# Sync-engine queue rewritten as one unrolled static schedule that also issues the DMA transposes formerly issued by ScalarE

A Trainium2 kernel in raw Bass, reviewed for correctness before it was run.

## The reference

~~~python
import numpy as np
import jax
import jax.numpy as jnp
def _softmax(x, axis=-1):
    return jax.nn.softmax(x, axis=axis)
def _gelu(x):
    return jax.nn.gelu(x, approximate=True)
def _silu(x):
    return jax.nn.silu(x)
def _sigmoid(x):
    return jax.nn.sigmoid(x)
def _layernorm(x, axis=-1, eps=1e-05):
    m = jnp.mean(x, axis=axis, keepdims=True)
    v = jnp.var(x, axis=axis, keepdims=True)
    return (x - m) / jnp.sqrt(v + eps)
def _scatter_add(tgt, idx, src, axis=0):
    return tgt.at[idx].add(src)
def _segment_sum(src, seg, n):
    return jax.ops.segment_sum(src, seg, n)
kernel_name = 'mk_adaln_ffn_d1_seqx_r4_cd39a7'
def setup_inputs(seed: int=0):
    np.random.seed(seed)
    _w = jnp.asarray
    def _rec_inputs():
        import jax
        import jax.numpy as jnp
        _rk = jax.random.key(seed)
        x = -7.109e-05 + 0.9999 * jax.random.normal(jax.random.fold_in(_rk, 1), (64, 64, 512), jnp.float32)
        _lenS = 64 - jax.random.randint(jax.random.fold_in(_rk, 7), (64,), 0, max(1, 64 // 4) + 1, jnp.int32)
        _lenS2 = 64 - jax.random.randint(jax.random.fold_in(_rk, 8), (64,), 0, max(1, 64 // 4) + 1, jnp.int32)
        itok_B_1_198 = jax.random.randint(jax.random.fold_in(_rk, 11), (64,), 1, 199, jnp.int32)
        return (x, itok_B_1_198)
    x, itok_B_1_198 = _rec_inputs()
    def _L0_cond_setup():
        import jax, jax.numpy as jnp
        import numpy as np
        B, C, T = (128, 64, 512)
        S, D = (200, 64)
        key = jax.random.key(seed)
        k1, k2, k3 = jax.random.split(key, 3)
        x = jax.random.normal(k1, (B, C, T), dtype=jnp.float32)
        conditions = jax.random.randint(k2, (B,), 0, S, dtype=jnp.int64)
        weights = jax.random.normal(k3, (S, C, D), dtype=jnp.float32) / jnp.sqrt(jnp.float32(C))
        return {'x': x, 'conditions': conditions, 'weights': weights}
    _L0_cond_all = _L0_cond_setup()
    _L0_cond_in = {k: v for k, v in _L0_cond_all.items() if k in ('weights',)}
    del _L0_cond_all
    def _L0_ffn_setup():
        import jax, jax.numpy as jnp
        import numpy as np
        ACT_BITS = 8
        HIDDEN = 512
        INTERMEDIATE = 1024
        EPS = 1e-05
        def fwht(x):
            shape = x.shape
            n = shape[-1]
            x = x.reshape(-1, n)
            h = 1
            while h < n:
                x = x.reshape(-1, n // (2 * h), 2, h)
                a, b = (x[:, :, 0, :], x[:, :, 1, :])
                x = jnp.stack((a + b, a - b), axis=2).reshape(-1, n)
                h *= 2
            return (x * (1.0 / np.sqrt(n))).reshape(shape)
        def _ste(x, q):
            return x + jax.lax.stop_gradient(q - x)
        def act_quant(x, bits):
            qb = float(2 ** (bits - 1) - 1)
            scale = qb / jnp.clip(jnp.max(jnp.abs(x), axis=-1, keepdims=True), EPS, None)
            q = jnp.clip(jnp.round(x * scale), -qb, qb) / scale
            return _ste(x, q)
        def weight_quant(w):
            scale = jnp.clip(jnp.mean(jnp.abs(w)), EPS, None)
            q = jnp.clip(jnp.round(w / scale), -1.0, 1.0) * scale
            return _ste(w, q)
        def hbitlinear(x, w, bits):
            xq = act_quant(fwht(x), bits)
            wq = weight_quant(w)
            return jnp.einsum('bsd,fd->bsf', xq, wq)
        key = jax.random.key(seed)
        k1, k2, k3 = jax.random.split(key, 3)
        hidden_states = jax.random.normal(k1, (4, 1024, HIDDEN), dtype=jnp.float32)
        w_up = jax.random.normal(k2, (INTERMEDIATE, HIDDEN), dtype=jnp.float32) * 0.02
        w_down = jax.random.normal(k3, (HIDDEN, INTERMEDIATE), dtype=jnp.float32) * 0.02
        return {'hidden_states': hidden_states, 'w_up': w_up, 'w_down': w_down}
    _L0_ffn_all = _L0_ffn_setup()
    _L0_ffn_in = {k: v for k, v in _L0_ffn_all.items() if k in ('w_up', 'w_down')}
    del _L0_ffn_all
    return {'x': x, 'itok_B_1_198': itok_B_1_198, 'L0_cond_weights': _L0_cond_in['weights'], 'L0_ffn_w_up': _L0_ffn_in['w_up'], 'L0_ffn_w_down': _L0_ffn_in['w_down']}
def reference(x, itok_B_1_198, L0_cond_weights, L0_ffn_w_up, L0_ffn_w_down):
    import jax
    import jax.numpy as jnp
    def _L0_cond_ref(x, conditions, weights):
        import jax, jax.numpy as jnp
        import numpy as np
        B, C, T = (128, 64, 512)
        S, D = (200, 64)
        w = weights[conditions]
        return jnp.einsum('bct,bcd->bdt', x, w)
    def _L0_ffn_ref(hidden_states, w_up, w_down):
        import jax, jax.numpy as jnp
        import numpy as np
        ACT_BITS = 8
        HIDDEN = 512
        INTERMEDIATE = 1024
        EPS = 1e-05
        def fwht(x):
            shape = x.shape
            n = shape[-1]
            x = x.reshape(-1, n)
            h = 1
            while h < n:
                x = x.reshape(-1, n // (2 * h), 2, h)
                a, b = (x[:, :, 0, :], x[:, :, 1, :])
                x = jnp.stack((a + b, a - b), axis=2).reshape(-1, n)
                h *= 2
            return (x * (1.0 / np.sqrt(n))).reshape(shape)
        def _ste(x, q):
            return x + jax.lax.stop_gradient(q - x)
        def act_quant(x, bits):
            qb = float(2 ** (bits - 1) - 1)
            scale = qb / jnp.clip(jnp.max(jnp.abs(x), axis=-1, keepdims=True), EPS, None)
            q = jnp.clip(jnp.round(x * scale), -qb, qb) / scale
            return _ste(x, q)
        def weight_quant(w):
            scale = jnp.clip(jnp.mean(jnp.abs(w)), EPS, None)
            q = jnp.clip(jnp.round(w / scale), -1.0, 1.0) * scale
            return _ste(w, q)
        def hbitlinear(x, w, bits):
            xq = act_quant(fwht(x), bits)
            wq = weight_quant(w)
            return jnp.einsum('bsd,fd->bsf', xq, wq)
        h = hbitlinear(hidden_states, w_up, ACT_BITS)
        h = jnp.square(jax.nn.relu(h))
        return hbitlinear(h, w_down, ACT_BITS)
    x = x + _L0_ffn_ref(_L0_cond_ref(x, itok_B_1_198, L0_cond_weights), L0_ffn_w_up, L0_ffn_w_down)
    return x
_drawn_inputs = setup_inputs
def setup_inputs(seed=0):
    import zlib
    import numpy as np
    out = dict(_drawn_inputs(seed))
    spreads = {}
    factors = {}
    for name, (base, spread) in spreads.items():
        noise = np.random.default_rng([zlib.crc32(name.encode()), seed]).standard_normal(out[name].shape)
        drawn = base * np.exp(spread * noise) if base else spread * noise
        out[name] = jnp.asarray(drawn.astype(out[name].dtype))
    for name, factor in factors.items():
        out[name] = (out[name] * factor).astype(out[name].dtype)
    return out
~~~

## The kernel before

This version passed the check below.

~~~python
import numpy as np
import concourse.bass as bass
from concourse import mybir
from contextlib import ExitStack
FP32 = mybir.dt.float32
FP32R = mybir.dt.float32r
BF16 = mybir.dt.bfloat16
INT16 = mybir.dt.int16
INT32 = mybir.dt.int32
ALU = mybir.AluOpType
ACT = mybir.ActivationFunctionType
AX = mybir.AxisListType
P = 128
B, C, T = 64, 64, 512
F = 1024
PAIRS = B // 2
KP = 2
TOK = KP * P
TILES = PAIRS // KP
TC = T // P
FC = F // P
S_SETS = 200
EPS = 1e-5
QB = 127.0
NORM_T = float(np.float32(1.0 / np.sqrt(T)))
NORM_F = 1.0 / 32.0
BIAS16 = 16384
RINT = float(3 << 22) + BIAS16
W_ELEMS = F * T
WQ = W_ELEMS // P // 4
FLOOR_ROOT = float(np.sqrt(EPS / NORM_F))
LOADED = 16 * 2 * KP
XLOADED = 16
W_PAIRS = PAIRS - 20
SPLIT = W_PAIRS // (2 * KP)
AHEAD = SPLIT + 2
def ffn_kernel(nc, x, cond, w_cond, w_up, w_down, had, out):
    x_v = x.rearrange("(j two) c t -> (two c) j t", two=2)
    out_v = out.rearrange("(j two) c t -> (two c) j t", two=2)
    w_up_v = w_up.rearrange("(a p) t -> p a t", p=P)
    w_down_v = w_down.rearrange("(q p) f -> p q f", p=P)
    ctx = ExitStack()
    with ctx:
        def sb(name, shape, dt):
            return ctx.enter_context(nc.sbuf_tensor(name, shape, dt))
        def pb(name, shape, dt):
            return ctx.enter_context(nc.psum_tensor(name, shape, dt))
        def sem(name):
            return ctx.enter_context(nc.semaphore(name))
        x_all = sb("x_all", [P, PAIRS, T], FP32)
        w_diag = sb("w_diag", [P, PAIRS, P], FP32)
        cond_sb = sb("cond_sb", [1, B], INT32)
        had_r = sb("had_r", [P, 2, 256], FP32R)
        ident = sb("ident", [P, P], BF16)
        ones = sb("ones", [P, P], FP32)
        w_upT = sb("w_upT", [P, TC, F], BF16)
        w_downT = sb("w_downT", [P, FC, T], BF16)
        x_half = [sb(f"x_half{h}", [P, KP, 256], FP32) for h in range(2)]
        y_hi = [sb(f"y_hi{i}", [P, TC, TOK], FP32R) for i in range(2)]
        y_lo = [sb(f"y_lo{i}", [P, TC, TOK], FP32R) for i in range(2)]
        z_rint = [sb(f"z_rint{k}", [P, T], FP32) for k in range(KP)]
        zq = [sb(f"zq{k}", [P, T], BF16) for k in range(KP)]
        zqT = [sb(f"zqT{i}", [P, TC, TOK], BF16) for i in range(2)]
        g = [sb(f"g{i}", [P, FC, TOK], FP32) for i in range(2)]
        g2 = sb("g2", [P, 2, 4, TOK], FP32)
        p4 = [gi[:, :, :].rearrange("p (h l a) n -> p h l (a n)", h=2, l=2) for gi in g]
        p_hi = [sb(f"p_hi{i}", [P, FC, TOK], FP32R) for i in range(2)]
        p_lo = [sb(f"p_lo{i}", [P, FC, TOK], FP32R) for i in range(2)]
        u_rint = sb("u_rint", [P, F], FP32)
        uq = [sb(f"uq{k}", [P, F], BF16) for k in range(KP)]
        uqT = [[sb(f"uqT{i}{k}", [P, FC, P], BF16) for k in range(KP)] for i in range(2)]
        out_sb = [sb(f"out_sb{k}", [P, T], FP32) for k in range(KP)]
        z_max = sb("z_max", [P, KP], FP32)
        z_col = sb("z_col", [P, 2, KP], FP32)
        z_kept = sb("z_kept", [P, TILES, 2 * KP], FP32)
        z_now = sb("z_now", [P, 2, KP], FP32)
        up_unit = sb("up_unit", [P, 2, KP], FP32)
        kappa = sb("kappa", [P, 2, KP], FP32)
        out_unit = sb("out_unit", [P, KP], FP32)
        u_max = sb("u_max", [P, KP], FP32)
        u_abs = sb("u_abs", [P, KP], FP32)
        u_mul = sb("u_mul", [P, KP], FP32)
        u_deq = sb("u_deq", [P, KP], FP32)
        w_abs = sb("w_abs", [P, 2, 2], FP32)
        w_scale = sb("w_scale", [P, 2], FP32)
        w_inv = sb("w_inv", [P, 2], FP32)
        up_scale = sb("up_scale", [P, 2], FP32)
        down_scale = sb("down_scale", [P, 1], FP32)
        w_junk = x_all[:, W_PAIRS:W_PAIRS + 2, :].rearrange("p j t -> p (j t)").bitcast(BF16)
        had_f = x_all[:, W_PAIRS + 2, :].rearrange("p (i n) -> p i n", i=2)
        w_raw = [x_all[:, W_PAIRS + 4 + 8 * n:W_PAIRS + 12 + 8 * n, :].rearrange("p j t -> p (j t)")
                 for n in range(2)]
        y_ps = pb("y_ps", [P, 2, TOK], FP32)
        z_ps = pb("z_ps", [P, T], FP32)
        h_ps = [pb(f"h_ps{i}", [P, 2, TOK], FP32) for i in range(2)]
        u_ps = pb("u_ps", [P, F], FP32)
        o_ps = [pb(f"o_ps{k}", [P, T], FP32) for k in range(KP)]
        w_ps = [u_ps[:, i * T:(i + 1) * T].bitcast(BF16) for i in range(2)]
        def sems(name, n):
            return [sem(f"{name}{i}") for i in range(n)]
        s_cond = sem("cond_loaded")
        s_x = sems("x_loaded", 2)
        s_wc = sems("w_cond_loaded", 2)
        s_had = sem("had_loaded")
        s_wraw = [sems("w_up_loaded", 2), sems("w_down_loaded", 2)]
        s_store = sems("out_stored", KP)
        s_zero = sem("w_diag_zeroed")
        s_const = sem("constants_ready")
        s_ident = sem("ident_ready")
        s_hr = sem("had_r_ready")
        s_wabs = [sems("w_up_abs", 2), sems("w_down_abs", 2)]
        s_wsum = sems("w_sum_ready", 2)
        s_wscale = sems("w_scale_ready", 2)
        s_winv = sems("w_inv_ready", 2)
        s_upnorm = sem("up_norm_ready")
        s_upinv = sem("up_norm_inverted")
        s_cols = sem("scale_columns_ready")
        s_wrint = sems("w_rint_ready", 2)
        s_wclip = sems("w_clip_ready", 2)
        s_wturn = sems("w_turned", 2)
        s_wT = sems("wT_ready", 2)
        s_turn = sem("turn_may_start")
        s_xh = sems("x_half_ready", 2)
        s_y = sems("y_ready", 2)
        s_yhi = sems("y_hi_ready", 2)
        s_ylo = sems("y_lo_ready", 2)
        s_z = sems("z_ready", KP)
        s_zmax = sems("z_max_ready", KP)
        s_zabs = sems("z_abs_ready", KP)
        s_zmul = sems("z_mul_ready", KP)
        s_zr = sems("z_rint_ready", KP)
        s_zq = sems("zq_ready", KP)
        s_zqT = sems("zqT_ready", KP)
        s_kept = sem("z_kept_ready")
        s_now = sem("z_now_ready")
        s_unit = sem("up_unit_ready")
        s_kappa = sem("kappa_ready")
        s_outunit = sem("out_unit_ready")
        s_h = sems("h_ready", 4)
        s_r = sems("relu_ready", 4)
        s_g = sems("g_ready", 2)
        s_g2 = sem("g2_ready")
        s_p4 = sem("p4_ready")
        s_phi = sems("p_hi_ready", KP)
        s_plo = sems("p_lo_ready", KP)
        s_u = sems("u_ready", KP)
        s_umax = sems("u_max_ready", KP)
        s_uabs = sems("u_abs_ready", KP)
        s_umul = sems("u_mul_ready", KP)
        s_udeq = sems("u_deq_ready", KP)
        s_ur = sems("u_rint_ready", KP)
        s_uq = sems("uq_ready", KP)
        s_uqT = sems("uqT_ready", KP)
        s_o = sems("o_ready", KP)
        s_out = sems("out_ready", KP)
        block = ctx.enter_context(nc.Block())
        def after(eng, semaphore, count):
            if isinstance(count, int) and count <= 0:
                return
            eng.wait_ge(semaphore, count)
        def value(eng, count):
            return count if isinstance(count, int) else eng.snap(count)
        def run_steps(eng, step, lags):
            def once_in(s):
                def once(when, stage, *args):
                    if s == when:
                        stage(*args)
                return once
            def stages_of(half, par, s):
                def run(stage, lag, *args):
                    if s is not None and not 0 <= s - lag < TILES:
                        return
                    q, r = divmod(par - lag, 2)
                    stage(2 * (half + q) + r, half + q, r, *args)
                return run
            first = (lags + 3) // 2 * 2
            for s in range(first):
                step(stages_of(s // 2, s % 2, s), once_in(s))
            with eng.Fori(first // 2, TILES // 2) as half:
                step(stages_of(half, 0, None), once_in(None))
                step(stages_of(half, 1, None), once_in(None))
            for s in range(TILES, TILES + lags):
                step(stages_of(s // 2, s % 2, s), once_in(s))
        @block.sync
        def _(sp):
            sp.dma_start(cond_sb[:, :], cond.rearrange("(o b) -> o b", o=1)).then_inc(s_cond, 16)
            def load_x(half, par):
                pair = sp.snap((2 * half + par) * KP)
                if not isinstance(half, int):
                    before = sp.snap(XLOADED * half)
                    sp.wait_ge(s_x[par], before)
                    sp.wait_ge(s_zero, 1)
                elif half:
                    sp.wait_ge(s_x[par], XLOADED * half)
                sp.dma_start(x_all[:, bass.ds(pair, KP), :],
                             x_v[:, bass.ds(pair, KP), :]).then_inc(s_x[par], XLOADED)
            def gather_w(half, par):
                pair = sp.snap((2 * half + par) * KP)
                before = LOADED * half if isinstance(half, int) else sp.snap(LOADED * half)
                after(sp, s_wc[par], before)
                sp.wait_ge(s_zero, 1)
                sp.wait_ge(s_cond, 16)
                for n in range(2 * KP):
                    row = sp.value_load(cond_sb[0:1, bass.ds(2 * pair + n, 1)],
                                        min_val=0, max_val=S_SETS - 1)
                    lo = C * (n % 2)
                    sp.dma_start(
                        w_diag[lo:lo + C, bass.ds(pair + n // 2, 1), lo:lo + C],
                        w_cond[bass.ds(row, 1), :, :].rearrange("s c d -> c s d"),
                    ).then_inc(s_wc[par], 16)
            def load_weight(n, h):
                view = (w_up_v, w_down_v)[n]
                rows = view.shape[1] // 2
                sp.dma_start(w_raw[n][:, 2 * WQ * h:2 * WQ * (h + 1)].rearrange("p (a n) -> p a n", a=rows),
                             view[:, h * rows:(h + 1) * rows, :]).then_inc(s_wraw[n][h], 16)
            def store(half, par):
                for k in range(KP):
                    done = sp.snap(2 * half + par + 1)
                    pair = sp.snap(KP * (2 * half + par) + k)
                    sp.wait_ge(s_out[k], done)
                    sp.wait_ge(s_zero, 1)
                    sp.dma_start(out_v[:, bass.ds(pair, 1), :],
                                 out_sb[k][:, :].rearrange("p (o t) -> p o t", o=1)).then_inc(s_store[k], 16)
            load_x(0, 0)
            sp.dma_start(had_f, had).then_inc(s_had, 16)
            load_weight(0, 0)
            gather_w(0, 0)
            load_weight(0, 1)
            load_x(0, 1)
            gather_w(0, 1)
            load_weight(1, 0)
            load_weight(1, 1)
            for half in range(1, SPLIT):
                for par in range(2):
                    load_x(half, par)
                    gather_w(half, par)
            sp.wait_ge(s_hr, 1)
            sp.wait_ge(s_wturn[0], 4)
            sp.wait_ge(s_wturn[1], 4)
            with sp.Fori(SPLIT, AHEAD) as half:
                for par in range(2):
                    load_x(half, par)
                    gather_w(half, par)
            with sp.Fori(0, TILES // 2 - AHEAD) as half:
                for par in range(2):
                    load_x(half + AHEAD, par)
                    gather_w(half + AHEAD, par)
                    store(half, par)
            with sp.Fori(TILES // 2 - AHEAD, TILES // 2) as half:
                for par in range(2):
                    store(half, par)
            for k in range(KP):
                sp.wait_ge(s_store[k], 16 * TILES)
        @block.gpsimd
        def _(pool):
            nc.gpsimd.memset(w_diag[:, :, :], 0.0).then_inc(s_zero, 1)
            nc.gpsimd.memset(ones[:, :], 1.0).then_inc(s_const, 1)
            nc.gpsimd.memset(ident[:, :], 0.0).then_inc(s_const, 1)
            pool.wait_ge(s_const, 2)
            nc.gpsimd.affine_select(out=ident[:, :], in_=ident[:, :], compare_op=ALU.not_equal, fill=1.0,
                                    base=0, pattern=[[-1, P]], channel_multiplier=1).then_inc(s_ident, 1)
            def x_outer(t, half, par, h):
                loaded, before = value(pool, XLOADED * (half + 1)), value(pool, t)
                pool.wait_ge(s_ident, 1)
                pool.wait_ge(s_x[par], loaded)
                after(pool, s_y[h], before)
                xt = x_all[:, bass.ds(t * KP, KP), :].rearrange("p j (h n) -> p j h n", h=2)
                nc.gpsimd.tensor_tensor(x_half[h][:, :, :], xt[:, :, 0, :], xt[:, :, 1, :],
                                        (ALU.add, ALU.subtract)[h]).then_inc(s_xh[h], 1)
            def keep_z(t, half, par):
                pool.wait_ge(s_zmul[0], t + 1)
                pool.wait_ge(s_zmul[1], t + 1)
                nc.gpsimd.tensor_copy(z_kept[:, bass.ds(t, 1), :].rearrange("p o n -> p (o n)"),
                                      z_col[:, :, :].rearrange("p w k -> p (w k)")).then_inc(s_kept, 1)
            def token_units(t, half, par):
                pool.wait_ge(s_kept, t + 1)
                nc.gpsimd.tensor_copy(z_now[:, :, :].rearrange("p w k -> p (w k)"),
                                      z_kept[:, bass.ds(t, 1), :].rearrange("p o n -> p (o n)")).then_inc(s_now, 1)
                for w in range(2):
                    pool.wait_ge(s_cols, 3)
                    pool.wait_ge(s_now, t + 1)
                    nc.gpsimd.tensor_scalar(up_unit[:, w, :], z_now[:, w, :], up_scale[:, w:w + 1], None,
                                            ALU.mult).then_inc(s_unit, 1)
                pool.wait_ge(s_unit, 2 * t + 2)
                for k in range(KP):
                    after(pool, s_udeq[k], t)
                nc.gpsimd.tensor_tensor(kappa[:, :, :], up_unit[:, :, :], up_unit[:, :, :], ALU.mult)\
                    .then_inc(s_kappa, 1)
                pool.wait_ge(s_cols, 3)
                pool.wait_ge(s_kappa, t + 1)
                nc.gpsimd.tensor_scalar(out_unit[:, :], kappa[:, 0, :], down_scale[:, 0:1], None, ALU.mult)\
                    .then_inc(s_outunit, 1)
            def p_low_pool(t, half, par, k):
                pool.wait_ge(s_phi[k], t + 1)
                after(pool, s_u[k], t - 1)
                i = slice(k * P, (k + 1) * P)
                nc.gpsimd.tensor_tensor(p_lo[par][:, :, i], g[par][:, :, i], p_hi[par][:, :, i].bitcast(FP32),
                                        ALU.subtract).then_inc(s_plo[k], 1)
            def u_unscale(t, half, par, k):
                pool.wait_ge(s_outunit, t + 1)
                pool.wait_ge(s_uabs[k], t + 1)
                after(pool, s_out[k], t)
                nc.gpsimd.tensor_tensor(u_deq[:, k:k + 1], u_abs[:, k:k + 1], out_unit[:, k:k + 1], ALU.mult)\
                    .then_inc(s_udeq[k], 1)
            def step(run, once):
                run(keep_z, 3)
                run(token_units, 6)
                run(x_outer, 0, 0)
                run(p_low_pool, 5, 0)
                run(p_low_pool, 5, 1)
                run(u_unscale, 6, 1)
                run(x_outer, 0, 1)
                run(u_unscale, 6, 0)
            run_steps(pool, step, 6)
        @block.scalar
        def _(act):
            def weight_abs(n):
                act.wait_ge(s_wraw[n][1], 16)
                if n == 1:
                    act.wait_ge(s_wabs[0][1], 1)
                nc.scalar.activation(w_junk, w_raw[n][:, 2 * WQ:4 * WQ], ACT.Abs,
                                     accum_out=w_abs[:, n, 1:2]).then_inc(s_wabs[n][1], 1)
            def weight_rint(n, u):
                act.wait_ge(s_winv[n], 1)
                part = w_raw[n][:, u * WQ:(u + 1) * WQ]
                nc.scalar.activation(part, part, ACT.Copy, scale=w_inv[:, n:n + 1], bias=RINT)\
                    .then_inc(s_wrint[n], 1)
            def y_high(t, half, par, h):
                act.wait_ge(s_y[h], t + 1)
                after(act, s_z[0], t - 1)
                after(act, s_z[1], t - 1)
                nc.scalar.activation(y_hi[par][:, 2 * h:2 * h + 2, :], y_ps[:, :, :], ACT.Copy)\
                    .then_inc(s_yhi[h], 1)
            def quant_z(t, half, par, k):
                act.wait_ge(s_zmul[k], t + 1)
                after(act, s_zq[k], t)
                nc.scalar.activation(z_rint[k][:, :], z_ps[:, :], ACT.Copy, scale=z_col[:, 1, k:k + 1],
                                     bias=RINT).then_inc(s_zr[k], 1)
            def turn_z(t, half, par, k):
                for u in range(4):
                    after(act, s_h[u], t - 1)
                act.wait_ge(s_zq[k], t + 1)
                act.sem_inc(s_turn, 1)
                act.dma_start(zqT[par][:, :, k * P:(k + 1) * P], zq[k][:, :], transpose=True)\
                    .then_inc(s_zqT[k], 16)
            def relu(t, half, par, u):
                act.wait_ge(s_h[u], t + 1)
                after(act, s_plo[0], t - 1)
                after(act, s_plo[1], t - 1)
                nc.scalar.activation(g[par][:, 2 * u:2 * u + 2, :], h_ps[u % 2][:, :, :], ACT.Relu)\
                    .then_inc(s_r[u], 1)
            def square(t, half, par, v):
                act.wait_ge(s_r[2 * v], t + 1)
                act.wait_ge(s_r[2 * v + 1], t + 1)
                part = g[par][:, 4 * v:4 * v + 4, :]
                nc.scalar.activation(part, part, ACT.Square).then_inc(s_g[v], 1)
            def p_high(t, half, par, k):
                act.wait_ge(s_p4, 2 * t + 2)
                after(act, s_u[k], t - 1)
                i = slice(k * P, (k + 1) * P)
                nc.scalar.activation(p_hi[par][:, :, i], g[par][:, :, i], ACT.Copy).then_inc(s_phi[k], 1)
            def quant_u(t, half, par, k):
                act.wait_ge(s_umul[k], t + 1)
                if k == 0:
                    after(act, s_uq[1], t)
                else:
                    act.wait_ge(s_uq[0], t + 1)
                nc.scalar.activation(u_rint[:, :], u_ps[:, :], ACT.Copy, scale=u_mul[:, k:k + 1],
                                     bias=RINT).then_inc(s_ur[k], 1)
            def cast_u_act(t, half, par, k):
                act.wait_ge(s_ur[k], t + 1)
                after(act, s_uqT[k], 16 * t)
                nc.scalar.activation(uq[k][:, :], u_rint[:, :], ACT.Copy, bias=-RINT).then_inc(s_uq[k], 1)
            def turn_u(t, half, par, k):
                after(act, s_o[k], t - 1)
                act.wait_ge(s_uq[k], t + 1)
                act.sem_inc(s_turn, 1)
                act.dma_start(uqT[par][k][:, :, :], uq[k][:, :], transpose=True).then_inc(s_uqT[k], 16)
            def step(run, once):
                run(y_high, 0, 0)
                once(2, weight_rint, 1, 1)
                once(1, weight_rint, 0, 2)
                once(1, weight_rint, 0, 3)
                once(0, weight_abs, 0)
                run(relu, 3, 0)
                run(relu, 3, 1)
                run(square, 3, 0)
                run(turn_z, 2, 1)
                run(relu, 3, 2)
                once(1, weight_abs, 1)
                run(quant_z, 1, 0)
                run(quant_u, 5, 0)
                run(turn_u, 6, 1)
                run(y_high, 0, 1)
                run(relu, 3, 3)
                once(1, weight_rint, 1, 0)
                run(p_high, 4, 0)
                run(square, 3, 1)
                run(turn_u, 5, 0)
                once(0, weight_rint, 0, 0)
                once(0, weight_rint, 0, 1)
                once(2, weight_rint, 1, 2)
                run(p_high, 4, 1)
                run(turn_z, 1, 0)
                once(2, weight_rint, 1, 3)
                run(quant_z, 1, 1)
                run(quant_u, 5, 1)
            run_steps(act, step, 6)
        @block.tensor
        def _(pe):
            def weight_sum(n):
                for h in range(2):
                    pe.wait_ge(s_wabs[n][h], 1)
                    mm = nc.tensor.matmul(o_ps[0][:, n:n + 1], ones[:, :], w_abs[:, n, h:h + 1],
                                          start=(h == 0), stop=(h == 1))
                mm.then_inc(s_wsum[n], 1)
            def weight_turn(n, u):
                pe.wait_ge(s_wclip[n], u + 1)
                after(pe, s_wT[n], u - 1)
                if n == 1 and u < 2:
                    pe.wait_ge(s_wT[0], u + 3)
                low = w_raw[n][:, u * WQ:(u + 1) * WQ].bitcast(BF16).rearrange("p (n two) -> p n two", two=2)
                for i in range(8):
                    mm = nc.tensor.transpose(w_ps[u % 2][:, i * P:(i + 1) * P],
                                             low[:, i * P:(i + 1) * P, 0], ident[:, :])
                mm.then_inc(s_wturn[n], 1)
            def project(t, half, par, h):
                pe.wait_ge(s_xh[h], t + 1)
                pe.wait_ge(s_wc[par], LOADED * (half + 1))
                if h == 0:
                    after(pe, s_ylo[1], t)
                else:
                    pe.wait_ge(s_ylo[0], t + 1)
                for l in range(2):
                    for j in range(KP):
                        mm = nc.tensor.matmul(y_ps[:, l, j * P:(j + 1) * P], x_half[h][:, j, l * P:(l + 1) * P],
                                              w_diag[:, bass.ds(t * KP + j, 1), :].rearrange("p o n -> p (o n)"),
                                              start=True, stop=True)
                mm.then_inc(s_y[h], 1)
            def had_z(t, half, par, k):
                pe.wait_ge(s_ylo[0], t + 1)
                pe.wait_ge(s_ylo[1], t + 1)
                if k == 0:
                    after(pe, s_zr[1], t)
                else:
                    pe.wait_ge(s_zr[0], t + 1)
                for blk in range(2):
                    for i in range(2):
                        for part in (y_hi, y_lo):
                            mm = nc.tensor.matmul(z_ps[:, blk * 256:(blk + 1) * 256],
                                                  part[par][:, 2 * blk + i, k * P:(k + 1) * P], had_r[:, i, :],
                                                  start=(i == 0 and part is y_hi),
                                                  stop=(i == 1 and part is y_lo))
                mm.then_inc(s_z[k], 1)
            def up(t, half, par, u):
                pe.wait_ge(s_zqT[0], 16 * t + 16)
                pe.wait_ge(s_zqT[1], 16 * t + 16)
                if isinstance(t, int) and t == 0:
                    pe.wait_ge(s_wT[0], u + 1)
                if u < 2:
                    after(pe, s_r[u + 2], t)
                else:
                    pe.wait_ge(s_r[u - 2], t + 1)
                for i in range(2):
                    f = 2 * u + i
                    for q in range(TC):
                        mm = nc.tensor.matmul(h_ps[u % 2][:, i, :], w_upT[:, q, f * P:(f + 1) * P],
                                              zqT[par][:, q, :], start=(q == 0), stop=(q == TC - 1))
                mm.then_inc(s_h[u], 1)
            def had_u(t, half, par, k):
                pe.wait_ge(s_plo[k], t + 1)
                if isinstance(t, int) and t == 0 and k == 0:
                    pe.wait_ge(s_wT[1], 4)
                if k == 0:
                    after(pe, s_ur[1], t)
                else:
                    pe.wait_ge(s_ur[0], t + 1)
                for blk in range(4):
                    for i in range(2):
                        for part in (p_hi, p_lo):
                            mm = nc.tensor.matmul(u_ps[:, blk * 256:(blk + 1) * 256],
                                                  part[par][:, 2 * blk + i, k * P:(k + 1) * P], had_r[:, i, :],
                                                  start=(i == 0 and part is p_hi),
                                                  stop=(i == 1 and part is p_lo))
                mm.then_inc(s_u[k], 1)
            def down(t, half, par, k):
                pe.wait_ge(s_uqT[k], 16 * t + 16)
                after(pe, s_out[k], t)
                for m in range(FC):
                    mm = nc.tensor.matmul(o_ps[k][:, :], uqT[par][k][:, m, :], w_downT[:, m, :],
                                          start=(m == 0), stop=(m == FC - 1))
                mm.then_inc(s_o[k], 1)
            pe.wait_ge(s_ident, 1)
            pe.wait_ge(s_hr, 1)
            pe.wait_ge(s_const, 2)
            def step(run, once):
                run(up, 3, 1)
                run(down, 7, 1)
                once(5, weight_turn, 1, 2)
                once(5, weight_turn, 1, 3)
                once(1, weight_sum, 0)
                run(project, 0, 0)
                run(up, 3, 0)
                once(1, weight_turn, 0, 0)
                run(had_z, 1, 0)
                once(3, weight_turn, 1, 0)
                run(had_u, 5, 0)
                run(up, 3, 2)
                run(down, 6, 0)
                once(4, weight_turn, 1, 1)
                run(project, 0, 1)
                once(2, weight_turn, 0, 2)
                once(1, weight_turn, 0, 1)
                once(1, weight_sum, 1)
                run(up, 3, 3)
                run(had_u, 5, 1)
                once(2, weight_turn, 0, 3)
                run(had_z, 1, 1)
            run_steps(pe, step, 7)
        @block.vector
        def _(dve):
            def weight_abs(n):
                dve.wait_ge(s_wraw[n][0], 16)
                nc.vector.tensor_reduce(w_abs[:, n, 0:1], w_raw[n][:, 0:2 * WQ], AX.X, ALU.add,
                                        apply_absolute_value=True).then_inc(s_wabs[n][0], 1)
            def weight_scale(n):
                dve.wait_ge(s_wsum[n], 1)
                nc.vector.tensor_scalar(w_scale[:, n:n + 1], o_ps[0][:, n:n + 1], 1.0 / W_ELEMS, EPS,
                                        ALU.mult, ALU.max).then_inc(s_wscale[n], 1)
                dve.wait_ge(s_wscale[n], 1)
                nc.vector.reciprocal(w_inv[:, n:n + 1], w_scale[:, n:n + 1]).then_inc(s_winv[n], 1)
                if n == 0:
                    nc.vector.tensor_scalar(up_scale[:, 0:1], w_scale[:, 0:1], NORM_T, None, ALU.mult)\
                        .then_inc(s_cols, 1)
                    dve.wait_ge(s_winv[0], 1)
                    nc.vector.tensor_scalar(up_scale[:, 1:2], w_inv[:, 0:1], FLOOR_ROOT / NORM_T, None, ALU.mult)\
                        .then_inc(s_cols, 1)
                else:
                    nc.vector.tensor_scalar(down_scale[:, :], w_scale[:, 1:2], NORM_F, None, ALU.mult)\
                        .then_inc(s_cols, 1)
            def weight_clip(n, u):
                dve.wait_ge(s_wrint[n], u + 1)
                part = w_raw[n][:, u * WQ:(u + 1) * WQ]
                nc.vector.tensor_scalar(part, part, RINT + 1.0, RINT - 1.0, ALU.min, ALU.max)\
                    .then_inc(s_wclip[n], 1)
            def weight_evac(n, u):
                dve.wait_ge(s_wturn[n], u + 1)
                src = w_ps[u % 2].bitcast(INT16)
                if n == 0:
                    src = src.rearrange("p (a q n) -> p a q n", a=2, q=TC)
                    dst = w_upT[:, :, 2 * u * P:(2 * u + 2) * P].rearrange("p q (a n) -> p a q n", a=2)
                else:
                    src = src.rearrange("p (m n) -> p m n", m=FC)
                    dst = w_downT[:, :, u * P:(u + 1) * P]
                nc.vector.tensor_scalar(dst, src, float(-BIAS16), None, ALU.add).then_inc(s_wT[n], 1)
            def y_low(t, half, par, h):
                dve.wait_ge(s_yhi[h], t + 1)
                after(dve, s_z[0], t - 1)
                after(dve, s_z[1], t - 1)
                i = slice(2 * h, 2 * h + 2)
                nc.vector.tensor_tensor(y_lo[par][:, i, :], y_ps[:, :, :], y_hi[par][:, i, :].bitcast(FP32),
                                        ALU.subtract).then_inc(s_ylo[h], 1)
            def z_absmax(t, half, par, k):
                dve.wait_ge(s_z[k], t + 1)
                nc.vector.tensor_reduce(z_max[:, k:k + 1], z_ps[:, :], AX.X, ALU.max,
                                        apply_absolute_value=True).then_inc(s_zmax[k], 1)
            def z_floor(t, half, par, k):
                dve.wait_ge(s_zmax[k], t + 1)
                after(dve, s_kept, t)
                nc.vector.tensor_scalar(z_col[:, 0, k:k + 1], z_max[:, k:k + 1], EPS / NORM_T, 1.0 / QB,
                                        ALU.max, ALU.mult).then_inc(s_zabs[k], 1)
            def z_invert(t, half, par, k):
                dve.wait_ge(s_zabs[k], t + 1)
                after(dve, s_zr[k], t)
                nc.vector.reciprocal(z_col[:, 1, k:k + 1], z_col[:, 0, k:k + 1]).then_inc(s_zmul[k], 1)
            def g_outer(t, half, par, n):
                dve.wait_ge(s_g[0], t + 1)
                dve.wait_ge(s_g[1], t + 1)
                after(dve, s_p4, 2 * t)
                nc.vector.tensor_tensor(g2[:, n, :, :], g[par][:, 0:4, :], g[par][:, 4:8, :],
                                        (ALU.add, ALU.subtract)[n]).then_inc(s_g2, 1)
            def g_inner(t, half, par, n):
                dve.wait_ge(s_g2, 2 * t + 2)
                nc.vector.tensor_tensor(p4[par][:, :, n, :],
                                        g2[:, :, 0:2, :].rearrange("p h a n -> p h (a n)"),
                                        g2[:, :, 2:4, :].rearrange("p h a n -> p h (a n)"),
                                        (ALU.add, ALU.subtract)[n]).then_inc(s_p4, 1)
            def p_low(t, half, par, k):
                dve.wait_ge(s_phi[k], t + 1)
                after(dve, s_u[k], t - 1)
                i = slice(k * P, (k + 1) * P)
                nc.vector.tensor_tensor(p_lo[par][:, :, i], g[par][:, :, i], p_hi[par][:, :, i].bitcast(FP32),
                                        ALU.subtract).then_inc(s_plo[k], 1)
            def u_absmax(t, half, par, k):
                dve.wait_ge(s_u[k], t + 1)
                nc.vector.tensor_reduce(u_max[:, k:k + 1], u_ps[:, :], AX.X, ALU.max,
                                        apply_absolute_value=True).then_inc(s_umax[k], 1)
            def u_floor(t, half, par, k):
                dve.wait_ge(s_umax[k], t + 1)
                dve.wait_ge(s_kappa, t + 1)
                after(dve, s_udeq[k], t)
                nc.vector.tensor_scalar(u_abs[:, k:k + 1], u_max[:, k:k + 1], kappa[:, 1, k:k + 1], 1.0 / QB,
                                        ALU.max, ALU.mult).then_inc(s_uabs[k], 1)
            def u_invert(t, half, par, k):
                dve.wait_ge(s_uabs[k], t + 1)
                after(dve, s_ur[k], t)
                nc.vector.reciprocal(u_mul[:, k:k + 1], u_abs[:, k:k + 1]).then_inc(s_umul[k], 1)
            def cast_z(t, half, par, k):
                dve.wait_ge(s_zr[k], t + 1)
                after(dve, s_zqT[k], 16 * t)
                nc.vector.tensor_scalar(zq[k][:, :], z_rint[k][:, :], -RINT, None, ALU.add)\
                    .then_inc(s_zq[k], 1)
            def cast_u(t, half, par, k):
                dve.wait_ge(s_ur[k], t + 1)
                after(dve, s_uqT[k], 16 * t)
                nc.vector.tensor_scalar(uq[k][:, :], u_rint[:, :], -RINT, None, ALU.add).then_inc(s_uq[k], 1)
            def residual(t, half, par, k):
                dve.wait_ge(s_o[k], t + 1)
                dve.wait_ge(s_udeq[k], t + 1)
                after(dve, s_store[k], 16 * t)
                nc.vector.scalar_tensor_tensor(
                    out=out_sb[k][:, :], in0=o_ps[k][:, :], scalar=u_deq[:, k:k + 1],
                    in1=x_all[:, bass.ds(t * KP + k, 1), :].rearrange("p o t -> p (o t)"),
                    op0=ALU.mult, op1=ALU.add).then_inc(s_out[k], 1)
            dve.wait_ge(s_had, 16)
            nc.vector.tensor_copy(had_r[:, :, :], had_f[:, :, :]).then_inc(s_hr, 1)
            def step(run, once):
                run(g_inner, 5, 0)
                once(2, weight_evac, 0, 0)
                once(5, weight_evac, 1, 1)
                once(1, weight_abs, 0)
                once(1, weight_scale, 0)
                run(cast_u, 6, 0)
                once(4, weight_clip, 1, 3)
                once(2, weight_scale, 1)
                run(cast_z, 2, 0)
                once(3, weight_clip, 1, 0)
                run(y_low, 1, 1)
                run(u_absmax, 6, 1)
                run(z_absmax, 2, 1)
                run(u_floor, 6, 1)
                once(5, weight_evac, 1, 2)
                run(z_floor, 2, 1)
                run(u_invert, 6, 1)
                once(5, weight_evac, 1, 3)
                run(residual, 7, 0)
                run(z_invert, 2, 1)
                run(g_outer, 4, 0)
                once(2, weight_evac, 0, 1)
                run(residual, 7, 1)
                once(3, weight_evac, 0, 2)
                run(g_outer, 4, 1)
                once(1, weight_clip, 0, 0)
                once(1, weight_abs, 1)
                once(3, weight_clip, 1, 1)
                once(3, weight_evac, 0, 3)
                run(cast_z, 2, 1)
                run(y_low, 0, 0)
                run(z_absmax, 1, 0)
                run(cast_u, 6, 1)
                once(1, weight_clip, 0, 1)
                once(3, weight_clip, 1, 2)
                run(z_floor, 1, 0)
                run(u_absmax, 5, 0)
                once(1, weight_clip, 0, 2)
                run(z_invert, 1, 0)
                run(u_floor, 5, 0)
                once(2, weight_clip, 0, 3)
                run(u_invert, 5, 0)
                run(g_inner, 4, 1)
                once(3, weight_evac, 1, 0)
            run_steps(dve, step, 7)
def hadamard(n):
    h = np.ones((1, 1), np.float32)
    while h.shape[0] < n:
        h = np.block([[h, h], [h, -h]])
    return np.ascontiguousarray(h, dtype=np.float32)
_INS = ['x', 'itok_B_1_198', 'L0_cond_weights', 'L0_ffn_w_up', 'L0_ffn_w_down']
def kernel(**inputs):
    import numpy as _np
    import concourse.bacc as _bacc
    from concourse import mybir as _mybir
    from concourse.bass_utils import run_bass_kernel_spmd as _run
    nc = _bacc.Bacc("TRN2", target_bir_lowering=False, num_devices=1)
    arrays, args = {}, []
    had = _np.ascontiguousarray(hadamard(256).reshape(2, 128, 256).transpose(1, 0, 2))
    for name, a in [(n, _np.ascontiguousarray(inputs[n])) for n in _INS] + [("hadamard", had)]:
        arrays[f"in_{name}_dram"] = a
        args.append(nc.dram_tensor(f"in_{name}_dram", a.shape, _mybir.dt.from_np(a.dtype), kind="ExternalInput").ap())
    out = nc.dram_tensor("out_0_dram", (64, 64, 512), _mybir.dt.float32, kind="ExternalOutput").ap()
    ffn_kernel(nc, *args, out)
    r = _run(nc, [arrays], core_ids=[0])
    return r.results[0]["out_0_dram"]
~~~

## The change

The change takes the `zq` and `uq` DMA transposes off ScalarE, so that ScalarE's in-order stream is never held by a transpose's waits. The sync engine now walks a fully unrolled schedule over 16 tiles. It interleaves transposes, input loads two tiles ahead, weight gathers and output stores at the lags the other engines use. With every count a Python integer, the snapped registers, the loops over `half` and the `s_turn` carrier semaphore are no longer needed.

~~~diff
--- before.py
+++ after.py
@@ -31,10 +31,9 @@
 FLOOR_ROOT = float(np.sqrt(EPS / NORM_F))
 LOADED = 16 * 2 * KP
 XLOADED = 16
 W_PAIRS = PAIRS - 20
-SPLIT = W_PAIRS // (2 * KP)
-AHEAD = SPLIT + 2
+RAW_FREE = W_PAIRS // KP
 def ffn_kernel(nc, x, cond, w_cond, w_up, w_down, had, out):
     x_v = x.rearrange("(j two) c t -> (two c) j t", two=2)
     out_v = out.rearrange("(j two) c t -> (two c) j t", two=2)
     w_up_v = w_up.rearrange("(a p) t -> p a t", p=P)
@@ -118,9 +117,8 @@
         s_wrint = sems("w_rint_ready", 2)
         s_wclip = sems("w_clip_ready", 2)
         s_wturn = sems("w_turned", 2)
         s_wT = sems("wT_ready", 2)
-        s_turn = sem("turn_may_start")
         s_xh = sems("x_half_ready", 2)
         s_y = sems("y_ready", 2)
         s_yhi = sems("y_hi_ready", 2)
         s_ylo = sems("y_lo_ready", 2)
@@ -183,73 +181,83 @@
                 step(stages_of(s // 2, s % 2, s), once_in(s))
         @block.sync
         def _(sp):
             sp.dma_start(cond_sb[:, :], cond.rearrange("(o b) -> o b", o=1)).then_inc(s_cond, 16)
-            def load_x(half, par):
-                pair = sp.snap((2 * half + par) * KP)
-                if not isinstance(half, int):
-                    before = sp.snap(XLOADED * half)
-                    sp.wait_ge(s_x[par], before)
-                    sp.wait_ge(s_zero, 1)
-                elif half:
-                    sp.wait_ge(s_x[par], XLOADED * half)
-                sp.dma_start(x_all[:, bass.ds(pair, KP), :],
-                             x_v[:, bass.ds(pair, KP), :]).then_inc(s_x[par], XLOADED)
-            def gather_w(half, par):
-                pair = sp.snap((2 * half + par) * KP)
-                before = LOADED * half if isinstance(half, int) else sp.snap(LOADED * half)
-                after(sp, s_wc[par], before)
+            def load_x(t):
+                if t >= 2:
+                    sp.wait_ge(s_x[t % 2], XLOADED * (t // 2))
+                if t >= RAW_FREE:
+                    sp.wait_ge(s_hr, 1)
+                    sp.wait_ge(s_wturn[0], 4)
+                    sp.wait_ge(s_wturn[1], 4)
+                sp.dma_start(x_all[:, t * KP:(t + 1) * KP, :],
+                             x_v[:, t * KP:(t + 1) * KP, :]).then_inc(s_x[t % 2], XLOADED)
+            def gather_w(t, j):
+                if j == 0 and t >= 2:
+                    sp.wait_ge(s_wc[t % 2], LOADED * (t // 2))
                 sp.wait_ge(s_zero, 1)
                 sp.wait_ge(s_cond, 16)
-                for n in range(2 * KP):
-                    row = sp.value_load(cond_sb[0:1, bass.ds(2 * pair + n, 1)],
+                pair = t * KP + j
+                for two in range(2):
+                    row = sp.value_load(cond_sb[0:1, 2 * pair + two:2 * pair + two + 1],
                                         min_val=0, max_val=S_SETS - 1)
-                    lo = C * (n % 2)
+                    lo = C * two
                     sp.dma_start(
-                        w_diag[lo:lo + C, bass.ds(pair + n // 2, 1), lo:lo + C],
+                        w_diag[lo:lo + C, pair:pair + 1, lo:lo + C],
                         w_cond[bass.ds(row, 1), :, :].rearrange("s c d -> c s d"),
-                    ).then_inc(s_wc[par], 16)
+                    ).then_inc(s_wc[t % 2], 16)
             def load_weight(n, h):
                 view = (w_up_v, w_down_v)[n]
                 rows = view.shape[1] // 2
                 sp.dma_start(w_raw[n][:, 2 * WQ * h:2 * WQ * (h + 1)].rearrange("p (a n) -> p a n", a=rows),
                              view[:, h * rows:(h + 1) * rows, :]).then_inc(s_wraw[n][h], 16)
-            def store(half, par):
-                for k in range(KP):
-                    done = sp.snap(2 * half + par + 1)
-                    pair = sp.snap(KP * (2 * half + par) + k)
-                    sp.wait_ge(s_out[k], done)
-                    sp.wait_ge(s_zero, 1)
-                    sp.dma_start(out_v[:, bass.ds(pair, 1), :],
-                                 out_sb[k][:, :].rearrange("p (o t) -> p o t", o=1)).then_inc(s_store[k], 16)
-            load_x(0, 0)
+            def turn_z(t, k):
+                for u in range(4):
+                    after(sp, s_h[u], t - 1)
+                sp.wait_ge(s_zq[k], t + 1)
+                sp.dma_start(zqT[t % 2][:, :, k * P:(k + 1) * P], zq[k][:, :], transpose=True)\
+                    .then_inc(s_zqT[k], 16)
+            def turn_u(t, k):
+                after(sp, s_o[k], t - 1)
+                sp.wait_ge(s_uq[k], t + 1)
+                sp.dma_start(uqT[t % 2][k][:, :, :], uq[k][:, :], transpose=True).then_inc(s_uqT[k], 16)
+            def store(t, k):
+                sp.wait_ge(s_out[k], t + 1)
+                sp.wait_ge(s_zero, 1)
+                sp.dma_start(out_v[:, KP * t + k:KP * t + k + 1, :],
+                             out_sb[k][:, :].rearrange("p (o t) -> p o t", o=1)).then_inc(s_store[k], 16)
+            load_x(0)
             sp.dma_start(had_f, had).then_inc(s_had, 16)
             load_weight(0, 0)
             gather_w(0, 0)
+            gather_w(0, 1)
             load_weight(0, 1)
-            load_x(0, 1)
-            gather_w(0, 1)
+            load_x(1)
+            gather_w(1, 0)
+            gather_w(1, 1)
             load_weight(1, 0)
             load_weight(1, 1)
-            for half in range(1, SPLIT):
-                for par in range(2):
-                    load_x(half, par)
-                    gather_w(half, par)
-            sp.wait_ge(s_hr, 1)
-            sp.wait_ge(s_wturn[0], 4)
-            sp.wait_ge(s_wturn[1], 4)
-            with sp.Fori(SPLIT, AHEAD) as half:
-                for par in range(2):
-                    load_x(half, par)
-                    gather_w(half, par)
-            with sp.Fori(0, TILES // 2 - AHEAD) as half:
-                for par in range(2):
-                    load_x(half + AHEAD, par)
-                    gather_w(half + AHEAD, par)
-                    store(half, par)
-            with sp.Fori(TILES // 2 - AHEAD, TILES // 2) as half:
-                for par in range(2):
-                    store(half, par)
+            for s in range(TILES + 8):
+                def at(lag, s=s):
+                    return 0 <= s - lag < TILES
+                if at(2):
+                    turn_z(s - 2, 1)
+                if at(-2):
+                    load_x(s + 2)
+                if at(6):
+                    turn_u(s - 6, 1)
+                if at(-2):
+                    gather_w(s + 2, 0)
+                if at(5):
+                    turn_u(s - 5, 0)
+                if at(-2):
+                    gather_w(s + 2, 1)
+                if at(7):
+                    store(s - 7, 0)
+                if at(1):
+                    turn_z(s - 1, 0)
+                if at(7):
+                    store(s - 7, 1)
             for k in range(KP):
                 sp.wait_ge(s_store[k], 16 * TILES)
         @block.gpsimd
         def _(pool):
@@ -335,15 +343,8 @@
                 act.wait_ge(s_zmul[k], t + 1)
                 after(act, s_zq[k], t)
                 nc.scalar.activation(z_rint[k][:, :], z_ps[:, :], ACT.Copy, scale=z_col[:, 1, k:k + 1],
                                      bias=RINT).then_inc(s_zr[k], 1)
-            def turn_z(t, half, par, k):
-                for u in range(4):
-                    after(act, s_h[u], t - 1)
-                act.wait_ge(s_zq[k], t + 1)
-                act.sem_inc(s_turn, 1)
-                act.dma_start(zqT[par][:, :, k * P:(k + 1) * P], zq[k][:, :], transpose=True)\
-                    .then_inc(s_zqT[k], 16)
             def relu(t, half, par, u):
                 act.wait_ge(s_h[u], t + 1)
                 after(act, s_plo[0], t - 1)
                 after(act, s_plo[1], t - 1)
@@ -370,13 +371,8 @@
             def cast_u_act(t, half, par, k):
                 act.wait_ge(s_ur[k], t + 1)
                 after(act, s_uqT[k], 16 * t)
                 nc.scalar.activation(uq[k][:, :], u_rint[:, :], ACT.Copy, bias=-RINT).then_inc(s_uq[k], 1)
-            def turn_u(t, half, par, k):
-                after(act, s_o[k], t - 1)
-                act.wait_ge(s_uq[k], t + 1)
-                act.sem_inc(s_turn, 1)
-                act.dma_start(uqT[par][k][:, :, :], uq[k][:, :], transpose=True).then_inc(s_uqT[k], 16)
             def step(run, once):
                 run(y_high, 0, 0)
                 once(2, weight_rint, 1, 1)
                 once(1, weight_rint, 0, 2)
@@ -384,25 +380,21 @@
                 once(0, weight_abs, 0)
                 run(relu, 3, 0)
                 run(relu, 3, 1)
                 run(square, 3, 0)
-                run(turn_z, 2, 1)
                 run(relu, 3, 2)
                 once(1, weight_abs, 1)
                 run(quant_z, 1, 0)
                 run(quant_u, 5, 0)
-                run(turn_u, 6, 1)
                 run(y_high, 0, 1)
                 run(relu, 3, 3)
                 once(1, weight_rint, 1, 0)
                 run(p_high, 4, 0)
                 run(square, 3, 1)
-                run(turn_u, 5, 0)
                 once(0, weight_rint, 0, 0)
                 once(0, weight_rint, 0, 1)
                 once(2, weight_rint, 1, 2)
                 run(p_high, 4, 1)
-                run(turn_z, 1, 0)
                 once(2, weight_rint, 1, 3)
                 run(quant_z, 1, 1)
                 run(quant_u, 5, 1)
             run_steps(act, step, 6)
~~~

## The check

The check is the build for the chip, then a run in the instruction-level simulator with its race detector on. The run must end, and the outputs must be finite and agree with the reference within bounds. The ways it can end:

A. it passes
B. a data race: two accesses to the same memory (SBUF, PSUM or DRAM) that nothing orders, a PSUM bank conflict among them
C. a semaphore race: a wait that different increments can meet, or an increment or clear that is not ordered with a wait and can change what the wait sees
D. deadlock or hang: instructions wait on each other for ever, whether the build finds the cycle, the simulator stops, or the run times out
E. NaN or inf turns up in an output or on the way
F. wrong values: finite, but they differ from the reference by more than the check allows
G. a read of memory that was never written or still holds another tile's data, or an access out of bounds
H. the build refuses the kernel: no space, an operand or instruction that the hardware rules do not allow, or a check of the builder such as low-precision accumulation
I. the chip stops the program with an error

## The review, before the run

**SP program order against the pipeline (largest risk).** SP is now one blocking stream, so a wait placed too early stops everything behind it.

- `turn_z(s-2, 1)` needs `cast_z(s-2, 1)` in DVE step s. That lies behind both `residual(s-7, ·)`, which need `s_store[k] >= 16*(s-7)`, and those stores are in SP step s-1. `down(s-7, 1)` needs `turn_u(s-7, 1)`, also SP step s-1.
- `turn_u(s-6, 1)` needs `cast_u(s-6, 1)` in DVE step s, which waits on `turn_u(s-7, 1)` from SP step s-1.
- `turn_u(s-5, 0)` and `turn_z(s-1, 0)` need casts at the head of DVE step s+1. These follow all of DVE step s and PE, ACT and Pool work up to step s. `keep_z(s-2)` and `token_units(s-5)` at the head of Pool step s+1 are also needed, and come before that step's `x_outer`. Nothing here needs more than SP step s-1 or the load of tile s, issued in SP step s-2.
- `turn_z(s-1, 0)` also waits for `s_h[u] >= s-2`, which is `up(s-3, u)` in PE step s. That is fed by `turn_z(s-3, ·)` from SP steps s-2 and s-1.
- `store(s-7, k)` needs only DVE step s. No cycle appears, and the four turns keep their old relative order.

**The recycled weight staging.** `load_x(6)` sits in SP step 4 and waits for `s_wturn[1] >= 4`, met in PE step 5.

- `up(2, 1)` stands before those two turns and needs `turn_z(2, 0)` (SP step 3) and `turn_z(2, 1)`. The latter is issued in step 4 just before `load_x(6)`.
- `weight_turn(1, 3)` needs `weight_evac(1, 1)` early in DVE step 5. That needs PE step 4 and tile 4, which was loaded in SP step 2.
- `RAW_FREE` is 12 // 2 = 6, exactly the tile that holds `w_junk`. Tile 7 holds `had_f`, and tiles 8 to 15 hold `w_raw`. Every load from tile 6 on waits for `s_hr` and both `s_wturn` counts.

**Waits ScalarE lost.** ScalarE no longer makes the turns' waits on `s_zq`, `s_uq` or `s_o`, and `s_zqT`/`s_uqT` now carry SP's history. Each remaining ACT stage has its own guard:

- `y_high` has `s_z`, and `had_z` waited on `s_ylo`.
- `quant_z` has `s_zq[k] >= t`.
- `quant_u` has the alternating `s_uq` waits.
- `relu` has `s_plo`, and `p_high` has `s_u`.

On PE, `h_ps`, `z_ps`, `u_ps` and `o_ps` are guarded by `s_r`, `s_zr`, `s_ur` and `s_out`. None relied on the transposes' ACT origin.

**Transpose buffers.** `zqT[t % 2]` is reused only after `s_h[u] >= t-1` for all four u, and `uqT[t % 2][k]` only after `s_o[k] >= t-1`. `zq` and `uq` are rewritten only after 16*t on their DMA semaphore.

**Semaphore counts.**

- `s_zqT`: `turn_z(t+1, k)` needs `cast_z(t+1, k)`, which waited for 16*(t+1). Two increments are never in flight together. `s_uqT` and `s_store` follow the same pattern.
- `s_wc`: four DMAs of 16 per tile give `LOADED` = 64. `j == 0` waits for all earlier tiles of that parity, and nobody waits on a partial sum.
- `s_x`: each load waits for the previous load of its parity.
- Final `s_store` is 16*16 = 256, matching the last wait.

**Coverage.** s runs 0 to 23. Loads 2 to 15 fall at s = 0 to 13, and the last store falls at s = 22. Tiles 0 and 1 are loaded ahead of the loop.

**DMA rules.** All transposes now share one HWDGE stream, SP. The Trainium skill's DMA page warns of two transposing streams in flight, and says a transpose beside ordinary DMAs needs nothing. Shapes, dtypes and alignment are unchanged.

**Build.** `SPLIT`, `AHEAD` and `s_turn` have no remaining uses. The 64 straight-line `value_load` results are short-lived. Waits now sit directly before a transposing `dma_start`, with no `sem_inc` between. Static waits already preceded plain DMAs in the old code, but not transposes.

**Numerics.** No arithmetic changed.

The least trusted place is SP step 4, where `load_x(6)` blocks the queue ahead of `turn_z(3, 0)`. The direct wait before the transposes comes next.

A 86%, B 3%, C 2%, D 5%, E 0.5%, F 1%, G 0.5%, H 1.5%, I 0.5%

Forecast: A

## The result

The version passed the check. It also gave the right result on a Trainium2 chip.

## Why

The version passed the check and gave the right result on the chip. The change leaves every formula alone. It moves the transposes' waits from ScalarE into the sync engine's one stream, so it needs that stream never to block ahead of something its own wait depends on.

**The staging gate in sync step 4.** The code order there is `turn_z(s - 2, 1)`, then `load_x(s + 2)`, so `turn_z(2, 1)` is issued before `load_x(6)`. The load waits for `sp.wait_ge(s_wturn[1], 4)`. The last two increments come from `once(5, weight_turn, 1, 2)` and `once(5, weight_turn, 1, 3)` on PE.

In PE step 5, `run(up, 3, 1)` stands ahead of both, and there it is `up(2, 1)`. It waits for 48 on both `s_zqT` semaphores. `turn_z(2, 0)` is in sync step 3 and `turn_z(2, 1)` is directly ahead of the load, so both are already issued. PE can pass `up(2, 1)` and reach the turns.

A small slip breaks this. Suppose `load_x` stood before `turn_z(s - 2, 1)`, or loads ran three tiles ahead, which would put `load_x(6)` in step 3 ahead of `turn_z(2, 0)`. The sync engine would then wait at the load for `weight_turn(1, 3)`. PE would wait at `up(2, 1)`, before that turn, for a transpose placed after the load. Neither moves: case D. Not run.

**The rest of the queue.** In step s, `turn_u(s - 5, 0)` and `turn_z(s - 1, 0)` need casts at the head of DVE step s+1, so all of DVE step s must finish.
- That step's `residual(s-7, k)` waits for `16 * t` on `s_store[k]`, met by stores in sync step s-1.
- Its `cast_u(s-6, 1)` and `cast_z(s-2, 1)` need transposes from step s-1.
- PE step s needs `turn_z(s-3, 0)` from step s-2, and `turn_z(s-3, 1)`, `turn_u(s-7, 1)` and `turn_u(s-6, 0)` from step s-1.
- Tile s was loaded in step s-2.

Every such need points to an earlier sync step, so the order closes.

**Transpose buffers.** `after(sp, s_h[u], t - 1)` for all four u keeps `zqT[t % 2]` until `up(t-2)` is done. `after(sp, s_o[k], t - 1)` does the same for `uqT[t % 2][k]` and `down(t-2, k)`. The casts keep `16 * t` on `s_zqT` and `s_uqT` before rewriting the source. Dropping the `s_h` loop would remove the explicit guard on `zqT`. Not run.

**Gather counts.** Each tile adds 64 to `s_wc[t % 2]`. `if j == 0 and t >= 2` waits for all earlier tiles of that parity, so `project` at `LOADED * (half + 1)` can be met only by its own tile and those before it. Without that wait the sum could mix two tiles in flight, as case C. Not run.

**One transposing stream.** `turn_z` and `turn_u` moved together, so all DMA transposes are issued from the sync engine. Leaving `turn_u` on ScalarE would have made two such streams.

**ScalarE without the old waits.** Its remaining stages carry their own guards: `s_z` for `y_high`, `s_zq[k]` for `quant_z`, `s_uq` for `quant_u`, `s_plo` for `relu` and `s_u` for `p_high`.

**Not settled.** No run shows a reordered queue or the staging waits removed. Some of those waits may already be implied by transposes earlier in the stream. No timing is printed, so whether the change is faster is open.

## On a chip

The Trainium skill's DMA page says that two streams transposing at once can silently corrupt both destinations on the chip; nothing shown says whether the simulator would report that. In this code every DMA transpose is issued from the sync engine (the weights' transposes run on PE), and the chip run was right. Chip speed is left open, since no timing is shown.

## The review in hindsight

The forecast was right. The deciding step was placing `load_x(6)` in sync step 4 and checking what stands ahead of `weight_turn(1, 3)` on PE. The review found that `up(2, 1)` "stands before those two turns" and that its second transpose is "issued in step 4 just before `load_x(6)`". That closes the likeliest deadlock with two lines of code order.

It also traced the steady state to the same result, that nothing needs more than the previous sync step or the load issued two steps earlier. It included the Pool stages at the head of step s+1, which are easy to skip.

Its second doubt, static waits directly before a transposing `dma_start`, was left as a small chance for the build. The passing build answers it. No real flaw was found.

## What to carry to other kernels

When work from several queues is merged into one in-order queue, list each entry's wait and trace its producer back to the queue entries it needs; all of them must come earlier. Do this separately for the first trips, where one-time setup gates such as recycled staging memory sit between the regular entries. When DMA transposes move to another issuing engine, check that all of them move or that the later stream's first transpose waits for the earlier stream's full completion count, since the DMA page describes silent corruption when two transposing streams overlap.
